# A change to a kernel

A Trainium2 kernel in raw Bass. Each change is traced through the code before it is run; then its result is given, and at the end why.

## The inputs

From the reference program:

~~~python
kernel_name = 'mk_vit_tower_postln_d1_tok_img1024_r4_6b3ebd'
~~~

The reference program's inputs, by name, type and shape:

~~~text
x: float32 [16, 3, 96, 96]
L0_tok_W_lin: float32 [256, 768]
L0_tok_b_lin: float32 [256]
L0_tok_class_token: float32 [1, 1, 256]
L0_tok_position_embeddings: float32 [1, 37, 256]
L0_attn_Wq: float32 [256, 1024]
L0_attn_Wk: float32 [256, 1024]
L0_attn_Wv: float32 [256, 512]
L0_attn_Wa: float32 [256, 8]
L0_attn_Wb: float32 [256, 8]
L0_attn_Wg: float32 [256, 512]
L0_attn_Wo: float32 [512, 256]
L0_attn_A_log: float32 [8]
L0_attn_dt_bias: float32 [8]
L0_attn_conv_q: float32 [1024, 4]
L0_attn_conv_k: float32 [1024, 4]
L0_attn_conv_v: float32 [512, 4]
L0_attn_o_norm_w: float32 [64]
L0_ffn_weight_q: int8 [256, 256]
L0_ffn_weight_scale: float32 [256]
L0_ffn_bias: float32 [256]
~~~

## The kernel

This version passes the check below. Parts that the changes do not touch are left out, as marked.

~~~python
from contextlib import ExitStack
import numpy as np
import concourse.bass as bass
from concourse import mybir
F32 = mybir.dt.float32
BF16 = mybir.dt.bfloat16
I8 = mybir.dt.int8
I32 = mybir.dt.int32
ALU = mybir.AluOpType
ACT = mybir.ActivationFunctionType
AX = mybir.AxisListType
P = 128
NSEQ, T, TP = 16, 37, 40
SEAT = 64
NCP = NSEQ // 2
ROWS = SEAT + TP
NTOK = NSEQ * T
HSEQ = NSEQ // 2
HTOK = HSEQ * T
D = 256
DC = D // P
NF = 6
NPATCH = T - 1
HPATCH = HSEQ * NPATCH
H, KD, VD = 8, 128, 64
NPAIR = H // 2
KS = 4
BL = 10
NB = TP // BL
CW = NCP * TP
EPS_NORM2 = 1e-12
EPS_RMS = 1e-5
EPS_LN = 1e-5
EPS_Q = 1e-6
MAGIC = 12582912.0
LOWM, LOWU = BL // 2, BL // 2 - 1
LOWN = (LOWM - 1) * LOWU
HIGHN = (BL - LOWM) * (BL - 1)
NR = LOWN + HIGHN
TRI = 2 * BL
QCOL = 488
GCOL = 384
PARA = 32
XPW = KS - 1 + NSEQ * TP
NC = 5
WARM = 8
# ... lines 47 to 53 stand in the diff
C_ME = C_IDB + CW
C_MD = C_ME + TP
# ... lines 56 to 62 stand in the diff
    return 0 if n < len(GROUPS[0]) else 1
def vit_layer(nc, xT, wlin, wq, wk, wv, wg, wab, wo, pos, vecs, taps, adt, onw, consts, sels, wffn, fvec, out):
    with ExitStack() as ctx:
        def sb(name, shape, dt=F32):
            return ctx.enter_context(nc.sbuf_tensor(name, shape, dt))
        def bank2(name):
            return ctx.enter_context(nc.psum_tensor(name, [P, 2, 512], F32))
        def sem(name):
            return ctx.enter_context(nc.semaphore(name))
        x_sb = sb("x_sb", [P, 2, NF, HPATCH])
        wlin_sb = sb("wlin_sb", [P, NF, D])
        cst = sb("cst", [P, C_END])
        pos_sb = sb("pos_sb", [P, DC, T])
        vec_sb = sb("vec_sb", [P, 2, DC])
        tap_sb = sb("tap_sb", [P, NPAIR * NC * KS])
        wab_sb = sb("wab_sb", [P, DC, 2 * H])
        adt_sb = sb("adt_sb", [PARA + H, 2])
        onw_sb = sb("onw_sb", [P, 1])
        wk_sb = sb("wk_sb", [P, NPAIR, DC, 2 * KD])
        wq_sb = sb("wq_sb", [P, NPAIR, DC, 2 * KD])
        wv_sb = sb("wv_sb", [P, NPAIR, DC, 2 * VD])
        wg_sb = sb("wg_sb", [P, NPAIR, DC, 2 * VD])
        wo_sb = sb("wo_sb", [P, NPAIR, D])
        wf8 = sb("wf8", [P, DC * D // 4], I32)
        wf = sb("wf", [P, DC, D], BF16)
        fv_sb = sb("fv_sb", [P, 2, D])
        idb16 = sb("idb16", [P, P], BF16)
        hT = sb("hT", [P, DC, NTOK])
        clsp = sb("clsp", [P, DC])
        posb = sb("posb", [P, DC, NPATCH])
        ebeta = sb("ebeta", [ROWS, NCP * H])
        ebeta1 = sb("ebeta1", [ROWS, NCP * H])
        rbeta = sb("rbeta", [ROWS, NCP * H])
        beta = sb("beta", [ROWS, NCP, H])
        expA = sb("expA", [PARA + H, 1])
        negA = sb("negA", [PARA + H, 1])
        zabs, zexp, zln, zpos, zsp = [sb(n, [PARA + H, HTOK]) for n in ("zabs", "zexp", "zln", "zpos", "zsp")]
        alpha = sb("alpha", [PARA + H, CW])
        rest = [sb(f"rest{j}", [PARA + H, CW]) for j in range(2)]
        mid = sb("mid", [PARA + H, CW], BF16)
        parts = sb("parts", [ROWS, 2, CW], BF16)
        sel32 = sb("sel32", [ROWS, H * ROWS])
        sel = sb("sel", [ROWS, H * ROWS], BF16)
        xp = [sb(f"xp{c}", [P, XPW]) for c in range(NC)]
        conv = [sb(f"conv{c}", [P, NTOK]) for c in range(NC)]
# ... lines 108 to 110 left out
        gateT = sb("gateT", [P, NPAIR, NTOK])
        dec = [sb(f"dec{h}", [ROWS, CW]) for h in range(2)]
        E = [[sb(f"E{p}{h}", [ROWS, NCP, 2, TP]) for h in range(2)] for p in range(2)]
        xgd = sb("xgd", [ROWS, 2 * NCP, BL])
        xgc = sb("xgc", [ROWS, 2 * NCP, BL])
        n2r = sb("n2r", [ROWS, 2 * NCP])
        n2 = sb("n2", [ROWS, 2 * NCP])
        rk2 = sb("rk2", [ROWS, 2 * NCP])
        cs = sb("cs", [ROWS, 2 * NCP])
        kn = [sb(f"kn{p}", [ROWS, 2 * NCP]) for p in range(2)]
        eq = sb("eq", [ROWS, 2, 2, NCP])
        half_c = sb("half_c", [ROWS, 2 * NCP])
        mhalf_c = sb("mhalf_c", [P, NCP])
        spr = [sb(f"spr{h}", [ROWS, NCP, NR]) for h in range(2)]
        tri = sb("tri", [ROWS, 2, NCP, BL])
        tric = sb("tric", [ROWS, 2, NCP, BL])
        tmp = sb("tmp", [ROWS, 2, NCP, BL])
        T0 = [sb(f"T0{h}", [ROWS, NCP, TP]) for h in range(2)]
        Zm = [sb(f"Zm{h}", [ROWS, NCP, TP]) for h in range(2)]
        Pm = [sb(f"Pm{h}", [ROWS, NCP, TP]) for h in range(2)]
        R = sb("R", [ROWS, NCP, 2, VD])
        W = [sb(f"W{h}", [ROWS, NCP, TP]) for h in range(2)]
        osb = [sb(f"osb{h}", [ROWS, NCP, VD]) for h in range(2)]
        osq = [sb(f"osq{h}", [ROWS, NCP, VD]) for h in range(2)]
        osum = [sb(f"osum{h}", [ROWS, NCP]) for h in range(2)]
        omean = [sb(f"omean{h}", [ROWS, NCP]) for h in range(2)]
        onrm = [sb(f"onrm{h}", [ROWS, NCP]) for h in range(2)]
        ogn = sb("ogn", [ROWS, NCP, 2, VD])
        OT = sb("OT", [P, NPAIR, NTOK])
        def tiles_in(flat, j=0):
            return flat[:, j * NT * D:(j + 1) * NT * D].rearrange("p (n d) -> p n d", d=D)
        h1, h1b = [tiles_in(x_sb[:, :, :, :].rearrange("p a f n -> p (a f n)"), j) for j in range(2)]
        hr = tiles_in(wlin_sb[:, :, :].rearrange("p f n -> p (f n)"))
        f2, x2 = [tiles_in(KQ[h][:, :, :, :].rearrange("p n x t -> p (n x t)")) for h in range(2)]
        hq = sb("hq", [P, NT, D], BF16)
        hqT = sb("hqT", [P, NT, DC, P], BF16)
        res = sb("res", [P, NT, D])
        st1 = sb("st1", [P, NT, 6])
        mv1 = sb("mv1", [P, NT, 2])
        rs1 = sb("rs1", [P, NT])
        amax = sb("amax", [P, NT])
        qs = sb("qs", [P, NT])
# ... lines 153 to 164 stand in the diff
        mask_d = cst[0:ROWS, C_MD:C_MD + TP]
        place = cst[0:ROWS, C_LOC:C_LOC + BL]
        def own_mask(b, r):
            return cst[r, C_DB + b * TP:C_DB + (b + 1) * TP]
        PA, PS, PR, PY = bank2("PA"), bank2("PS"), bank2("PR"), bank2("PY")
        PSN = PS[:, :, :].rearrange("p b n -> p (b n)").rearrange("p (n c) -> p n c", c=P)
        PYN = PY[:, :, :].rearrange("p b n -> p (b n)").rearrange("p (n c) -> p n c", c=P)
        SC = (PSN, PYN)
        XG = PR[0:ROWS, :, GCOL:GCOL + NCP * BL].rearrange("p h (n m) -> p h n m", m=BL)
        HOME = (PS, PY)
        PAN = PA[:, :, :].rearrange("p b n -> p (b n)").rearrange("p (n c) -> p n c", c=P)
        PX = [(PR[:, 0, :], PR[:, 1, :], PS[:, 0, :])[n // 2][0:rows_of(n), (n % 2) * D:(n % 2 + 1) * D] for n in range(NT)]
        PF = [(PY[:, 0, :], PY[:, 1, :], PS[:, 1, :])[n // 2][0:rows_of(n), (n % 2) * D:(n % 2 + 1) * D] for n in range(NT)]
        PQT = [PA[:, group_of(n), :].bitcast(BF16)[:, (n % 3) * DC * P:(n % 3 + 1) * DC * P]
               .rearrange("p (c t) -> p c t", c=DC)[:, :, 0:rows_of(n)] for n in range(NT)]
# ... lines 180 to 189 stand in the diff
        zeroed = sem("zeroed")
        warm_zeroed = sem("warm_zeroed")
        patch_done = sem("patch_done")
        h_step = sem("h_step")
        beta_done = sem("beta_done")
        alphaz_done = sem("alphaz_done")
        beta_act = sem("beta_act")
        alpha_act = sem("alpha_act")
        alpha_dve = sem("alpha_dve")
        beta_dve = sem("beta_dve")
        parts_step = sem("parts_step")
        proj_done = [sem(f"proj_done{c}") for c in range(NC)]
        xp_copied = [sem(f"xp_copied{c}") for c in range(NC)]
        gate_done = [sem(f"gate_done{x}") for x in range(2)]
        gate_silu = [sem(f"gate_silu{x}") for x in range(2)]
        conv0_made = [sem(f"conv0_made{c}") for c in range(NC)]
        conv_tap = [sem(f"conv_tap{c}") for c in range(NC)]
        silu_done = [sem(f"silu_done{c}") for c in range(NC)]
        sq_done = [sem(f"sq_done{h}") for h in range(2)]
        qnorm_done = [sem(f"qnorm_done{h}") for h in range(2)]
        eq_made = sem("eq_made")
        vtrans_done = [sem(f"vtrans_done{x}") for x in range(2)]
        r_made = [sem(f"r_made{x}") for x in range(2)]
        spread_a_done = [sem(f"spread_a_done{h}") for h in range(2)]
        decay_scanned = [sem(f"decay_scanned{h}") for h in range(2)]
        scores_done = [sem(f"scores_done{h}") for h in range(2)]
        e_made = [sem(f"e_made{h}") for h in range(2)]
        gather_done = [sem(f"gather_done{h}") for h in range(2)]
        blk_step = sem("blk_step")
        kn_made = sem("kn_made")
        xgc_made = sem("xgc_made")
        spread_made = [sem(f"spread_made{h}") for h in range(2)]
        rep_done = [sem(f"rep_done{h}") for h in range(2)]
        tri_step = sem("tri_step")
        t0_made = [sem(f"t0_made{h}") for h in range(2)]
        z_done = [sem(f"z_done{h}") for h in range(2)]
        p_done = [sem(f"p_done{h}") for h in range(2)]
        round_done = [sem(f"round_done{h}") for h in range(2)]
        z_masked = [sem(f"z_masked{h}") for h in range(2)]
        p_copied = [sem(f"p_copied{h}") for h in range(2)]
        o_done = [sem(f"o_done{h}") for h in range(2)]
        w_made = [sem(f"w_made{h}") for h in range(2)]
        osb_made = [sem(f"osb_made{h}") for h in range(2)]
        osq_made = [sem(f"osq_made{h}") for h in range(2)]
        o_step = [sem(f"o_step{h}") for h in range(2)]
        onrm_made = [sem(f"onrm_made{h}") for h in range(2)]
        ogn_made = [sem(f"ogn_made{h}") for h in range(2)]
        otrans_done = [sem(f"otrans_done{x}") for x in range(2)]
        ot_made = sem("ot_made")
        wo_ready = sem("wo_ready")
        ffn_weights_made = sem("ffn_weights_made")
# ... lines 241 to 246 stand in the diff
        q_step = [sem(f"q_step{g}") for g in range(2)]
        hr_made = sem("hr_made")
        hq_made = sem("hq_made")
        qT_done = sem("qT_done")
        hqT_made = sem("hqT_made")
        ffn_done = sem("ffn_done")
        scaled_made = sem("scaled_made")
        x2_made = [sem(f"x2_made{g}") for g in range(2)]
        ln2_step = [sem(f"ln2_step{g}") for g in range(2)]
        rs2_made = sem("rs2_made")
        nmr_made = sem("nmr_made")
        res_made = sem("res_made")
        late_res_made = sem("late_res_made")
        stored = sem("stored")
        block = ctx.enter_context(nc.Block())
        @block.sync
        def _(sp):
            for j in range(NF):
                sp.dma_start(x_sb[:, 0, j, :], xT[0, j]).then_inc(patch_loaded[j], 16)
                sp.dma_start(wlin_sb[:, j, :], wlin[j]).then_inc(patch_loaded[j], 16)
# ... lines 267 to 279 stand in the diff
            sp.dma_start(onw_sb[:, :], onw).then_inc(tail_loaded, 16)
            n0 = len(GROUPS[0])
            sp.wait_ge(res_made, n0)
            sp.dma_start(out[0:n0 * P, :].rearrange("(n p) d -> p n d", p=P), res[:, 0:n0, :]).then_inc(stored, 16)
            sp.wait_ge(late_res_made, 1)
            sp.dma_start(out[3 * P:4 * P, :], res[:, 3, :]).then_inc(stored, 16)
            sp.wait_ge(late_res_made, 2)
            sp.dma_start(out[4 * P:NTOK, :], res[0:TAIL, 4, :]).then_inc(stored, 16)
            sp.wait_ge(stored, 16 * 3)
        @block.gpsimd
        def _(gp):
            for c in range(NC):
                gp.memset(xp[c][:, :], 0.0).then_inc(zeroed, 1)
            gp.memset(alpha[:, :], 0.0).then_inc(zeroed, 1)
            gp.memset(parts[:, :, :], 0.0).then_inc(zeroed, 1)
            for h in range(2):
                gp.memset(KQ[h][:, :, :, T:], 0.0).then_inc(zeroed, 1)
                gp.memset(qsq[h][:, :, T:], 0.0).then_inc(zeroed, 1)
            gp.memset(vT[:, :].rearrange("p (n s) -> p n s", s=SEAT)[:, :, T:], 0.0).then_inc(zeroed, 1)
# ... lines 299 to 304 stand in the diff
            gp.wait_ge(cst_loaded, 16)
            gp.wait_ge(zeroed, ZEROED)
            def k_norm(v):
                gp.wait_ge(blk_step, 5 * v + 3)
                if v > 1:
                    gp.wait_ge(r_made[0], v - 1)
                    gp.wait_ge(r_made[1], v - 1)
                gp.tensor_tensor(kn[v % 2][:, :], n2[:, :], half_c[:, :], ALU.pow).then_inc(kn_made, 1)
            def o_scale(h, u):
                gp.wait_ge(o_step[h], 2 * u + 2)
                if u > 0:
                    gp.wait_ge(ogn_made[h], u)
                gp.tensor_tensor(onrm[h][:, :], omean[h][:, :], mhalf_c[0:ROWS, :], ALU.pow).then_inc(onrm_made[h], 1)
            def o_normed(h, u):
                gp.wait_ge(onrm_made[h], u + 1)
                gp.wait_ge(osb_made[h], u + 1)
                if u > 0:
                    gp.wait_ge(otrans_done[0], u)
                    gp.wait_ge(otrans_done[1], u)
                gp.tensor_tensor(ogn[:, :, h, :], osb[h][:, :, :], onrm[h][:, :].unsqueeze(2).broadcast_to([ROWS, NCP, VD]),
                                 ALU.mult).then_inc(ogn_made[h], 1)
            k_norm(0)
            k_norm(1)
            o_scale(1, 0)
            o_normed(1, 0)
            o_scale(0, 0)
            o_normed(0, 0)
            k_norm(2)
            k_norm(3)
            o_scale(0, 1)
            o_scale(1, 1)
            o_normed(0, 1)
            o_normed(1, 1)
            o_scale(0, 2)
            o_scale(1, 2)
            o_normed(0, 2)
            o_normed(1, 2)
            o_scale(0, 3)
            o_scale(1, 3)
# ... lines 344 to 354 stand in the diff
                gp.tensor_tensor(h1b[0:r, n, :], h1[0:r, n, :], fv_sb[0:r, 1, :], ALU.add).then_inc(h1b_made, 1)
            def residual(n):
# ... lines 357 to 370 stand in the diff
            act.dma_start(vec_sb[:, :, :], vecs).then_inc(small_loaded, 16)
            act.dma_start(wab_sb[:, :, :], wab).then_inc(small_loaded, 16)
            act.dma_start(adt_sb[:, :], adt).then_inc(small_loaded, 16)
            act.dma_start(tap_sb[:, :], taps).then_inc(small_loaded, 16)
            def copy_xp(c, half, w):
                if w > 0:
                    act.wait_ge(conv_tap[c], 3 * w)
                dst = xp[c][:, KS - 1:XPW].rearrange("p (n t) -> p n t", t=TP)
                act.wait_ge(proj_done[c], 2 * w + half + 1)
                act.activation(dst[:, half * HSEQ:(half + 1) * HSEQ, 0:T],
                               PA[:, half, 0:HTOK].rearrange("p (n t) -> p n t", t=T),
                               ACT.Copy).then_inc(xp_copied[c], 1)
            def tap0(c, w):
                act.wait_ge(xp_copied[c], 2 * w + 2)
                if w > 0:
                    act.wait_ge(silu_done[c], w)
                j = (w * NC + c) * KS
                act.activation(conv[c][:, :].rearrange("p (n t) -> p n t", t=T),
                               xp[c][:, 0:NSEQ * TP].rearrange("p (n t) -> p n t", t=TP)[:, :, 0:T], ACT.Copy,
                               scale=tap_sb[:, j:j + 1]).then_inc(conv0_made[c], 1)
            def silu(c, w):
                act.wait_ge(conv_tap[c], 3 * w + 3)
                src = conv[c][:, :].rearrange("p (n t) -> p n t", t=T)
                if c < 4:
                    if w > 0:
                        act.wait_ge(scores_done[c // 2], w)
                    dst = KQ[c // 2][:, :, c % 2, 0:T]
                else:
                    if w > 0:
                        act.wait_ge(vtrans_done[0], w)
                        act.wait_ge(vtrans_done[1], w)
                    dst = vT[:, :].rearrange("p (n s) -> p n s", s=SEAT)[:, :, 0:T]
                act.activation(dst, src, ACT.Silu).then_inc(silu_done[c], 1)
            def square_q(h, v):
                act.wait_ge(silu_done[2 * h + 1], v + 1)
                if v > 0:
                    act.wait_ge(qnorm_done[h], v)
                act.activation(qsq[h][:, :, 0:T], KQ[h][:, :, 1, 0:T], ACT.Square).then_inc(sq_done[h], 1)
            def gate(half, p):
                act.wait_ge(gate_done[half], p + 1)
                act.activation(gateT[:, p, half * HTOK:(half + 1) * HTOK], PA[:, half, 0:HTOK],
                               ACT.Silu).then_inc(gate_silu[half], 1)
            def copy_p(h, u):
# ... lines 414 to 416 left out
                act.activation(Pm[h][:, :, :].rearrange("p n t -> p (n t)"), HOME[h][0:ROWS, 1, 0:NCP * TP],
                               ACT.Copy).then_inc(p_copied[h], 1)
# ... lines 419 to 423 left out
            def copy_o(h, u):
# ... lines 425 to 427 left out
                act.activation(osb[h][:, :, :].rearrange("p n v -> p (n v)"), HOME[h][0:ROWS, 1, :], ACT.Copy).then_inc(osb_made[h], 1)
            def softplus_abs():
                act.wait_ge(alphaz_done, 1)
                act.activation(zabs[:, :], PY[0:PARA + H, 0, 0:HTOK], ACT.Abs, bias=adt_sb[:, 1:2]).then_inc(alpha_act, 1)
            def softplus_log():
# ... lines 433 to 435 left out
                act.activation(zln[:, :], zexp[:, :], ACT.Ln, bias=1.0).then_inc(alpha_act, 1)
# ... lines 437 to 446 left out
            act.wait_ge(zeroed, ZEROED)
# ... lines 448 to 528 left out
            copy_xp(3, 1, 3)
            tap0(3, 3)
            tap0(2, 3)
            copy_xp(4, 0, 2)
            copy_xp(4, 1, 2)
            tap0(4, 2)
            copy_p(0, 1)
            silu(1, 3)
            copy_p(1, 1)
            copy_xp(4, 0, 3)
            silu(4, 2)
            copy_xp(4, 1, 3)
            gate(1, 0)
            tap0(4, 3)
            gate(0, 0)
            square_o(1, 1)
            square_o(0, 1)
            gate(1, 1)
            silu(3, 3)
            copy_o(1, 1)
            square_q(0, 3)
            gate(1, 2)
            copy_o(0, 1)
            silu(2, 3)
            copy_p(1, 2)
            gate(0, 1)
            silu(0, 3)
            square_q(1, 3)
            copy_p(0, 2)
            gate(0, 2)
            silu(4, 3)
            square_o(1, 2)
            copy_o(1, 2)
            square_o(0, 2)
            copy_o(0, 2)
            copy_p(1, 3)
            copy_p(0, 3)
            gate(1, 3)
            square_o(0, 3)
            copy_o(0, 3)
            square_o(1, 3)
            copy_o(1, 3)
# ... lines 571 to 605 stand in the diff
            dve.wait_ge(small_loaded, 16 * 5)
            for m in range(DC):
                dve.tensor_scalar(posb[:, m, :], pos_sb[:, m, 1:T], vec_sb[:, 0, m:m + 1], None, ALU.add).then_inc(h_step, 1)
            dve.tensor_tensor(clsp[:, :], vec_sb[:, 1, :], pos_sb[:, :, 0], ALU.add).then_inc(h_step, 1)
            dve.wait_ge(zeroed, ZEROED)
            dve.wait_ge(h_step, 3)
            hv = hT[:, :, :].rearrange("p c (n t) -> p c n t", t=T)
            for m in range(DC):
                dve.tensor_copy(hv[:, m, :, 0], clsp[:, m:m + 1].broadcast_to([P, NSEQ])).then_inc(h_step, 1)
            for half in range(2):
                for m in range(DC):
                    dve.wait_ge(patch_done, half * DC + m + 1)
                    src = (PA, PS)[m][:, half, 0:HPATCH].rearrange("p (n t) -> p n t", t=NPATCH)
                    dve.tensor_tensor(hv[:, m, half * HSEQ:(half + 1) * HSEQ, 1:T], src,
                                      posb[:, m:m + 1, :].broadcast_to([P, HSEQ, NPATCH]),
                                      ALU.add).then_inc(h_step, 1)
            def tap(c, j, w):
                if j == 1:
                    dve.wait_ge(conv0_made[c], w + 1)
                else:
                    dve.wait_ge(conv_tap[c], 3 * w + j - 1)
                i = (w * NC + c) * KS + j
                y_c = conv[c][:, :].rearrange("p (n t) -> p n t", t=T)
                dve.scalar_tensor_tensor(y_c, xp[c][:, j:j + NSEQ * TP].rearrange("p (n t) -> p n t", t=TP)[:, :, 0:T],
                                         tap_sb[:, i:i + 1], y_c, ALU.mult, ALU.add).then_inc(conv_tap[c], 1)
            def softplus_max():
                dve.wait_ge(alpha_act, 2)
                dve.tensor_scalar(zpos[:, :], PY[0:PARA + H, 0, 0:HTOK], adt_sb[:, 1:2], 0.0, ALU.add, ALU.max).then_inc(alpha_dve, 1)
            def softplus_sum():
                dve.wait_ge(alpha_act, 4)
                dve.wait_ge(alpha_dve, 2)
                dve.tensor_tensor(zsp[:, :], zln[:, :], zpos[:, :], ALU.add).then_inc(alpha_dve, 1)
            def make_beta():
                dve.wait_ge(beta_act, 1)
                dve.tensor_scalar(ebeta1[:, :], ebeta[:, :], 1.0, None, ALU.add).then_inc(beta_dve, 1)
                dve.wait_ge(beta_dve, 1)
                dve.reciprocal(rbeta[:, :], ebeta1[:, :]).then_inc(beta_dve, 1)
                dve.wait_ge(beta_dve, 2)
                dve.tensor_scalar(beta[:, :, :].rearrange("p n h -> p (n h)"), rbeta[:, :], 2.0, None, ALU.mult).then_inc(beta_dve, 1)
            def split_alpha():
                dve.wait_ge(sel_loaded, 16)
                dve.tensor_copy(sel[:, :], sel32[:, :]).then_inc(parts_step, 1)
                dve.wait_ge(alpha_act, 5)
# ... lines 649 to 651 left out
                dve.tensor_tensor(rest[0][:, :], alpha[:, :], parts[0:n, 0, :], ALU.subtract).then_inc(parts_step, 1)
# ... lines 653 to 656 left out
                dve.tensor_tensor(rest[1][:, :], rest[0][:, :], mid[:, :], ALU.subtract).then_inc(parts_step, 1)
                dve.wait_ge(parts_step, 6)
                dve.tensor_copy(parts[0:n, 1, :], rest[1][:, :]).then_inc(parts_step, 1)
            def scan(h, v):
# ... lines 661 to 665 left out
                dve.tensor_tensor_scan(dec[h][:, :], PR[0:ROWS, h, 0:CW], idb, 0.0,
                                       ALU.mult, ALU.add).then_inc(decay_scanned[h], 1)
# ... lines 668 to 677 left out
            def block_scales(v):
# ... lines 679 to 685 left out
                dve.tensor_reduce(n2r[:, :], xgd[:, :, :], AX.X, ALU.add).then_inc(blk_step, 1)
# ... lines 687 to 690 left out
            def scaled_block(v):
                b = 5 * v
                dve.wait_ge(blk_step, b + 3)
                dve.reciprocal(rk2[:, :], n2[:, :]).then_inc(blk_step, 1)
# ... lines 695 to 737 left out
            def sub_difference(m, v):
                dve.wait_ge(tri_step, v * TRI + 2 * (BL - m))
                dve.tensor_tensor(tri[:, :, :, 0:m], tri[:, :, :, 0:m], tmp[:, :, :, 0:m], ALU.subtract).then_inc(tri_step, 1)
# ... lines 741 to 754 left out
            def rhs(half, v):
# ... lines 756 to 760 left out
                n = slice(half * NCP // 2, (half + 1) * NCP // 2)
# ... lines 762 to 770 left out
            def w_round(h, j, u):
# ... lines 772 to 775 left out
                dve.tensor_tensor(W[h][:, :, :], Pm[h][:, :, :],
                                  HOME[h][0:ROWS, 0, 0:NCP * TP].rearrange("p (n t) -> p n t", t=TP),
                                  ALU.subtract).then_inc(w_made[h], 1)
            def o_norm(h, u):
# ... lines 780 to 782 left out
                dve.tensor_reduce(osum[h][:, :], osq[h][:, :, :], AX.X, ALU.add).then_inc(o_step[h], 1)
                dve.wait_ge(o_step[h], 2 * u + 1)
                dve.wait_ge(eq_made, u + 1)
                dve.scalar_tensor_tensor(omean[h][:, :], osum[h][:, :], 1.0 / VD, eq[:, u % 2, h, :],
                                         ALU.mult, ALU.add).then_inc(o_step[h], 1)
# ... lines 788 to 1008 left out
            sub_difference(6, 3)
            sub_product(5, 3)
            sub_difference(5, 3)
            w_round(0, 2, 2)
            sub_product(4, 3)
            gated(0)
            sub_difference(4, 3)
            w_round(1, 2, 2)
            sub_product(3, 3)
            sub_difference(3, 3)
            sub_product(2, 3)
            sub_difference(2, 3)
            sub_product(1, 3)
            sub_difference(1, 3)
            sub_end(3)
            expand(1, 3)
            expand(0, 3)
            q_norm(3)
            o_norm(0, 2)
            rhs(1, 3)
            z_masked_out(1, 3)
            z_masked_out(0, 3)
            w_round(0, 0, 3)
            rhs(0, 3)
            w_round(1, 0, 3)
            o_norm(1, 2)
            w_round(0, 1, 3)
            gated(1)
            w_round(1, 1, 3)
            w_round(0, 2, 3)
            ffn_weights()
            w_round(1, 2, 3)
            o_norm(0, 3)
            o_norm(1, 3)
            gated(2)
            gated(3)
            def bank_full(n):
                return min(n // 2 * 2 + 2, NT)
            def moments(g, norm, step):
                st, mv = ((st1, mv1), (st2, mv2))[norm]
                k = len(GROUPS[g])
                t = slice(GROUPS[g][0], GROUPS[g][-1] + 1)
                for i, n in enumerate(GROUPS[g]):
# ... lines 1052 to 1069 stand in the diff
                    r = rows_of(n)
                    dve.wait_ge(h1_made, n + 1)
                    dve.tensor_reduce(amax[0:r, n:n + 1], h1[0:r, n, :], AX.X, ALU.max, apply_absolute_value=True).then_inc(q_step[g], 1)
                dve.wait_ge(q_step[g], len(GROUPS[g]))
                dve.tensor_scalar(qs[:, t], amax[:, t], EPS_Q, 1.0 / 127.0, ALU.max, ALU.mult).then_inc(q_step[g], 1)
                dve.wait_ge(q_step[g], len(GROUPS[g]) + 1)
                dve.reciprocal(rqs[:, t], qs[:, t]).then_inc(q_step[g], 1)
            def clip(g):
                for n in GROUPS[g]:
                    dve.wait_ge(qT_done, GROUPS[g][-1] + 1)
                    dve.tensor_scalar(hqT[:, n, :, 0:rows_of(n)], PQT[n], -128.0, 127.0, ALU.max, ALU.min).then_inc(hqT_made, 1)
            def scaled(g):
                for n in GROUPS[g]:
                    r = rows_of(n)
                    dve.wait_ge(ffn_done, min(bank_full(n), GROUPS[g][-1] + 1))
                    dve.scalar_tensor_tensor(f2[0:r, n, :], PF[n], qs[0:r, n:n + 1], fv_sb[0:r, 0, :],
                                             ALU.mult, ALU.mult).then_inc(scaled_made, 1)
            def residuals():
                for n in GROUPS[1]:
                    r = rows_of(n)
                    dve.wait_ge(scaled_made, n + 1)
                    dve.wait_ge(h1b_made, n + 1)
                    dve.tensor_tensor(x2[0:r, n, :], f2[0:r, n, :], h1b[0:r, n, :], ALU.add).then_inc(x2_made[1], 1)
            def stats2(g):
                for i, n in enumerate(GROUPS[g]):
                    r = rows_of(n)
                    dve.wait_ge(x2_made[g], i + 1)
                    dve.bn_stats(st2[0:r, n, :], x2[0:r, n, :]).then_inc(ln2_step[g], 1)
                moments(g, 1, ln2_step)
            def late_norm2():
                dve.wait_ge(rs2_made, 2)
                for n in GROUPS[1]:
                    r = rows_of(n)
# ... lines 1103 to 1121 stand in the diff
            pe.wait_ge(warm_zeroed, 1)
            for i in range(WARM):
                pe.matmul((PY, PR, PS, PA)[i // 2][:, i % 2, :], warm[:, 0:P], warm[:, :], start=True, stop=True)
            for half in range(2):
                for j in range(NF):
                    if half == 0:
                        pe.wait_ge(patch_loaded[j], 32)
                    else:
                        pe.wait_ge(late_patch_loaded[j], 16)
                    for m in range(DC):
                        mm = pe.matmul((PA, PS)[m][:, half, 0:HPATCH], wlin_sb[:, j, m * P:(m + 1) * P],
                                       x_sb[:, half, j, :], start=(j == 0), stop=(j == NF - 1))
                        if j == NF - 1:
                            mm.then_inc(patch_done, 1)
            read = {}
            def take(bank, sem, value):
                if bank in read:
                    pe.wait_ge(*read[bank])
                read[bank] = (sem, value)
# ... lines 1141 to 1154 stand in the diff
                                   hT[:, k, half * HTOK:(half + 1) * HTOK], start=(k == 0), stop=(k == DC - 1))
                mm.then_inc(gate_done[half], 1)
            def alpha_of():
                for par in range(2):
                    for c in range(DC):
                        mm = pe.matmul(PY[par * PARA:par * PARA + H, 0, 0:HTOK], wab_sb[:, c, 0:H],
                                       hT[:, c, :].rearrange("p (n x t) -> p n x t", x=2, t=T)[:, :, par, :],
                                       start=(c == 0), stop=(c == DC - 1))
                mm.then_inc(alphaz_done, 1)
            def beta_of():
                for n in range(NCP):
                    for s in range(2):
                        for c in range(DC):
                            at = (2 * n + s) * T
                            mm = pe.matmul(PR[s * SEAT:s * SEAT + T, 0, n * H:(n + 1) * H], hT[:, c, at:at + T], wab_sb[:, c, H:2 * H],
                                           start=(c == 0), stop=(c == DC - 1))
                mm.then_inc(beta_done, 1)
            def spread_alpha(h, v):
                if v > 0:
                    pe.wait_ge(parts_step, 7)
                    pe.wait_ge(tri_step, v * TRI - 2)
                    pe.wait_ge(eq_made, v)
                else:
                    pe.wait_ge(cst_loaded, 16)
                    pe.wait_ge(sel_loaded, 16)
                    pe.wait_ge(alpha_act, 5)
                    pe.wait_ge(beta_act, 1)
                at = (2 * v + h) * ROWS
                if v == 0:
                    n = PARA + H
                    mm = pe.matmul(PR[0:ROWS, h, 0:CW], sel32[0:n, at:at + ROWS], alpha[:, :], start=True, stop=True)
                else:
                    for j in range(2):
                        mm = pe.matmul(PR[0:ROWS, h, 0:CW], sel[:, at:at + ROWS], parts[:, j, :], start=(j == 0), stop=(j == 1))
                mm.then_inc(spread_a_done[h], 1)
            def scores(h, v):
                pe.wait_ge(silu_done[2 * h], v + 1)
                pe.wait_ge(silu_done[2 * h + 1], v + 1)
                if v == 0:
                    pe.wait_ge(alpha_dve, 2)
                take(("home", h, 0), e_made[h], v + 1)
                take(("home", h, 1), e_made[h], v + 1)
# ... lines 1197 to 1209 left out
            def replicate(h, v):
                pe.wait_ge(spread_made[h], 2 * v + 2)
                for s in range(2):
                    r = slice(s * SEAT, s * SEAT + TP)
# ... lines 1214 to 1222 left out
            def gather(h, v):
                pe.wait_ge(e_made[h], v + 1)
                for b in range(NB):
                    for s in range(2):
                        r = slice(s * SEAT, s * SEAT + TP)
# ... lines 1228 to 1230 left out
            def z_product(h, u):
                pe.wait_ge(t0_made[h], u + 1)
                take(("home", h, 0), z_masked[h], u + 1)
                for n in range(NCP):
                    for s in range(2):
                        r = slice(s * SEAT, s * SEAT + TP)
# ... lines 1237 to 1239 left out
            def p_product(h, u):
                pe.wait_ge(t0_made[h], u + 1)
                take(("home", h, 1), p_copied[h], u + 1)
                for n in range(NCP):
                    for s in range(2):
                        r = slice(s * SEAT, s * SEAT + TP)
# ... lines 1246 to 1248 left out
            def inverse_round(h, j, u):
# ... lines 1250 to 1256 left out
                for n in range(NCP):
                    for s in range(2):
                        r = slice(s * SEAT, s * SEAT + TP)
                        mm = pe.matmul(HOME[h][r, 0, n * TP:(n + 1) * TP], Zm[h][r, n, :], moving[r, n, :], start=True, stop=True)
                mm.then_inc(round_done[h], 1)
            def output(h, u):
# ... lines 1263 to 1266 left out
                for n in range(NCP):
                    for s in range(2):
                        r = slice(s * SEAT, s * SEAT + TP)
# ... lines 1270 to 1278 left out
            def first_out(n):
                t = slice(n * P, n * P + rows_of(n))
                pe.wait_ge(wo_ready, 1)
                pe.wait_ge(ot_made, 2)
                pe.wait_ge(tri_step, NPAIR * TRI - 2)
                pe.wait_ge(eq_made, NPAIR)
                if n == NT - 1:
                    pe.wait_ge(w_made[0], 3 * NPAIR)
# ... lines 1287 to 1290 left out
            def third_out(n):
                t = slice(n * P, n * P + rows_of(n))
                pe.wait_ge(ot_made, 3)
                pe.matmul(PX[n], OT[:, 2, t], wo_sb[:, 2, :], start=False, stop=False)
            def last_out(n):
                t = slice(n * P, n * P + rows_of(n))
                pe.wait_ge(ot_made, 4)
                pe.matmul(PX[n], OT[:, 3, t], wo_sb[:, 3, :], start=False, stop=(n % 2 == 1 or n == NT - 1)).then_inc(x1_done, 1)
# ... lines 1299 to 1470 left out
            def q_trans(n):
                r = rows_of(n)
                pe.wait_ge(hq_made, n + 1)
                for c in range(DC):
                    mm = pe.transpose(PQT[n][:, c, :], hq[0:r, n, c * P:(c + 1) * P], idb16[0:r, 0:r])
                mm.then_inc(qT_done, 1)
            def ffn(n):
# ... lines 1478 to 1480 left out
                for c in range(DC):
                    mm = pe.matmul(PF[n], hqT[:, n, c, 0:rows_of(n)], wf[:, c, :], start=(c == 0), stop=(c == DC - 1))
                mm.then_inc(ffn_done, 1)
            pe.wait_ge(ffn_weights_made, 2)
            for g in range(2):
                for n in GROUPS[g]:
                    q_trans(n)
                for n in GROUPS[g]:
# ... lines 1489 to 1512 left out
def by_pair(w, width):
    return w.reshape(DC, P, NPAIR, width).transpose(2, 1, 0, 3)
def kernel(**inputs):
# ... lines 1516 to 1523 left out
    ck = g("attn_conv_k").reshape(NPAIR, 2, KD, KS)
    cq = g("attn_conv_q").reshape(NPAIR, 2, KD, KS)
    cv = g("attn_conv_v").reshape(NPAIR, 2 * VD, KS)
# ... lines 1527 to 1531 left out
    arrays = {
        "xT": x, "wlin": wlin,
        "wq": by_pair(g("attn_Wq"), 2 * KD), "wk": by_pair(g("attn_Wk"), 2 * KD),
        "wv": by_pair(g("attn_Wv"), 2 * VD), "wg": by_pair(g("attn_Wg"), 2 * VD), "wab": wab,
        "wo": g("attn_Wo").reshape(NPAIR, P, D).transpose(1, 0, 2), "pos": pos, "vecs": vecs,
# ... lines 1537 to 1550 left out
~~~

## The check

Each version is built for the chip and then run in the instruction-level simulator with its race detector on. The run must end, and the outputs must be finite and agree with the reference within bounds. A version can fail by a data race, a semaphore race, a deadlock, NaN or inf, wrong values, a read of memory that it has not written, or a refusal by the build. The simulator fills memory that was never written with NaN and refuses most reads of bytes that still belong to an earlier tile. The race detector takes semaphore waits and drains, with what follows from them, as order. Queue order serves between TensorE's matmuls and transposes, except in the row-tile case below; on another engine it does not order a compute instruction's write after an earlier compute instruction's read, whatever the distance. It also counts as data races, when nothing orders them, two engines on one PSUM bank and 32-partition quadrant, reads included; two matmuls from different row tiles of one tiling mode into one bank and quadrant; and two Pool instructions in which different Q7 cores both read or both write the same 16 partitions, the cores being counted from each operand's start partition. A wait on an engine's compute instruction covers its earlier compute instructions. Most reads of SBUF or PSUM bytes last written under another tensor's name are refused, padding included.

## Change 1, to the kernel above

~~~diff
--- before.py
+++ after.py
@@ -47,7 +47,6 @@
 NT = 5
 TAIL = NTOK - (NT - 1) * P
 GROUPS = ((0, 1, 2), (3, 4))
-LN_STEPS = tuple(2 * len(g) + 1 for g in GROUPS)
 Q_STEPS = tuple(len(g) + 2 for g in GROUPS)
 C_ID = 0
 C_IDB = C_ID + P
@@ -56,7 +55,7 @@
 C_LOC = C_MD + TP
 C_DB = C_LOC + BL
 C_END = C_DB + NB * TP
-ZEROED = NC + 2 + 4 + 1 + 6
+ZEROED = NC + 2 + 4 + 1 + 7
 def rows_of(n):
     return P if n < NT - 1 else TAIL
 def group_of(n):
@@ -153,12 +152,13 @@
         rqs = sb("rqs", [P, NT])
         st2 = sb("st2", [P, NT, 6])
         mv2 = sb("mv2", [P, NT, 2])
-        ve = sb("ve", [P, 2, NT])
         rs2 = sb("rs2", [P, NT])
         nm1 = sb("nm1", [P, NT])
         nmr = sb("nmr", [P, NT])
         warm = sb("warm", [P, 512], BF16)
         ones = sb("ones", [P, 1])
+        eps_c = sb("eps_c", [P, 1])
+        sd = sb("sd", [P, 2, NT])
         ident = cst[:, C_ID:C_ID + P]
         idb = cst[0:ROWS, C_IDB:C_IDB + CW]
         mask_e = cst[0:ROWS, C_ME:C_ME + TP]
@@ -180,10 +180,11 @@
         small_loaded = sem("small_loaded")
         cst_loaded = sem("cst_loaded")
         sel_loaded = sem("sel_loaded")
-        wk_loaded = [sem(f"wk_loaded{p}") for p in range(NPAIR)]
-        wq_loaded = [sem(f"wq_loaded{p}") for p in range(NPAIR)]
-        wv_loaded = [sem(f"wv_loaded{p}") for p in range(NPAIR)]
-        wg_loaded = [sem(f"wg_loaded{p}") for p in range(NPAIR)]
+        wk_loaded = sem("wk_loaded")
+        wq_loaded = sem("wq_loaded")
+        wv_loaded = sem("wv_loaded")
+        wg_loaded = sem("wg_loaded")
+        pair_loaded = [sem(f"pair_loaded{p}") for p in range(1, NPAIR)]
         tail_loaded = sem("tail_loaded")
         patch_loaded = [sem(f"patch_loaded{j}") for j in range(NF)]
         late_patch_loaded = [sem(f"late_patch_loaded{j}") for j in range(NF)]
@@ -241,6 +242,7 @@
         x1_done = sem("x1_done")
         ln1_step = [sem(f"ln1_step{g}") for g in range(2)]
         rs1_made = sem("rs1_made")
+        sd_made = [sem(f"sd_made{g}") for g in range(2)]
         nm1_made = sem("nm1_made")
         h1_made = sem("h1_made")
         h1b_made = sem("h1b_made")
@@ -267,13 +269,13 @@
             for j in range(NF):
                 sp.dma_start(x_sb[:, 1, j, :], xT[1, j]).then_inc(late_patch_loaded[j], 16)
             for p in range(NPAIR):
-                sp.dma_start(wk_sb[:, p, :, :], wk[p]).then_inc(wk_loaded[p], 16)
-                sp.dma_start(wq_sb[:, p, :, :], wq[p]).then_inc(wq_loaded[p], 16)
-                sp.dma_start(wv_sb[:, p, :, :], wv[p]).then_inc(wv_loaded[p], 16)
+                sp.dma_start(wk_sb[:, p, :, :], wk[p]).then_inc(pair_loaded[p - 1] if p else wk_loaded, 16)
+                sp.dma_start(wq_sb[:, p, :, :], wq[p]).then_inc(pair_loaded[p - 1] if p else wq_loaded, 16)
+                sp.dma_start(wv_sb[:, p, :, :], wv[p]).then_inc(pair_loaded[p - 1] if p else wv_loaded, 16)
                 if p == 0:
                     sp.dma_start(cst[:, :], consts).then_inc(cst_loaded, 16)
                     sp.dma_start(sel32[:, :], sels).then_inc(sel_loaded, 16)
-                sp.dma_start(wg_sb[:, p, :, :], wg[p]).then_inc(wg_loaded[p], 16)
+                sp.dma_start(wg_sb[:, p, :, :], wg[p]).then_inc(pair_loaded[p - 1] if p else wg_loaded, 16)
             sp.dma_start(wo_sb[:, :, :], wo).then_inc(tail_loaded, 16)
             sp.dma_start(wf8[:, :], wffn).then_inc(tail_loaded, 16)
             sp.dma_start(fv_sb[:, :, :], fvec.unsqueeze(0).broadcast_to([P, 2, D])).then_inc(tail_loaded, 16)
@@ -299,6 +301,7 @@
             gp.memset(half_c[:, :], 0.5).then_inc(zeroed, 1)
             gp.memset(mhalf_c[:, :], -0.5).then_inc(zeroed, 1)
             gp.memset(ones[:, :], 1.0).then_inc(zeroed, 1)
+            gp.memset(eps_c[:, :], EPS_LN).then_inc(zeroed, 1)
             gp.memset(mv1[:, :, :], 0.0).then_inc(zeroed, 1)
             gp.memset(mv2[:, :, :], 0.0).then_inc(zeroed, 1)
             gp.memset(amax[:, :], 1.0).then_inc(zeroed, 1)
@@ -344,11 +347,6 @@
             o_normed(0, 3)
             o_normed(1, 3)
             gp.wait_ge(tail_loaded, 16 * 4)
-            def deviation(g, norm):
-                step, rs, made = ((ln1_step, rs1, rs1_made), (ln2_step, rs2, rs2_made))[norm]
-                t = slice(GROUPS[g][0], GROUPS[g][-1] + 1)
-                gp.wait_ge(step[g], LN_STEPS[g])
-                gp.tensor_tensor(rs[:, t], ve[:, norm, t], mhalf_c[:, 0:len(GROUPS[g])], ALU.pow).then_inc(made, 1)
             def with_bias(n):
                 gp.wait_ge(h1_made, n + 1)
                 r = rows_of(n)
@@ -357,14 +355,10 @@
                 gp.wait_ge(scaled_made, n + 1)
                 gp.wait_ge(h1b_made, n + 1)
                 gp.tensor_tensor(x2[:, n, :], f2[:, n, :], h1b[:, n, :], ALU.add).then_inc(x2_made[0], 1)
-            deviation(0, 0)
-            deviation(1, 0)
             for n in range(NT):
                 with_bias(n)
             for n in GROUPS[0]:
                 residual(n)
-            deviation(0, 1)
-            deviation(1, 1)
         @block.scalar
         def _(act):
             act.dma_start(pos_sb[:, :, :], pos).then_inc(small_loaded, 16)
@@ -571,35 +565,36 @@
             gate(0, 3)
             def norm1(n):
                 act.wait_ge(nm1_made, group_of(n) + 1)
+                if n == 2:
+                    act.wait_ge(ln1_step[1], 1)
                 r = rows_of(n)
                 act.activation(h1[0:r, n, :], PX[n], ACT.Identity, bias=nm1[0:r, n:n + 1],
                                scale=rs1[0:r, n:n + 1]).then_inc(h1_made, 1)
+            def deviation(g, norm):
+                step, mv = ((ln1_step, mv1), (ln2_step, mv2))[norm]
+                t = slice(GROUPS[g][0], GROUPS[g][-1] + 1)
+                act.wait_ge(step[g], 2 * len(GROUPS[g]))
+                act.activation(sd[:, norm, t], mv[:, t, 1], ACT.Sqrt, bias=eps_c[:, 0:1]).then_inc(sd_made[g], 1)
             def rounded(n):
                 g, r = group_of(n), rows_of(n)
                 act.wait_ge(q_step[g], Q_STEPS[g])
                 act.activation(hr[0:r, n, :], h1[0:r, n, :], ACT.Copy, bias=MAGIC, scale=rqs[0:r, n:n + 1]).then_inc(hr_made, 1)
-            def integers(n):
-                r = rows_of(n)
-                act.wait_ge(hr_made, n + 1)
-                act.activation(hq[0:r, n, :], hr[0:r, n, :], ACT.Copy, bias=-MAGIC).then_inc(hq_made, 1)
             def norm2(n):
                 act.wait_ge(nmr_made, 1)
                 act.activation(res[:, n, :], x2[:, n, :], ACT.Identity, bias=nmr[:, n:n + 1],
                                scale=rs2[:, n:n + 1]).then_inc(res_made, 1)
+            deviation(0, 0)
+            for n in GROUPS[0]:
+                norm1(n)
+            deviation(1, 0)
+            for n in GROUPS[1]:
+                norm1(n)
             for n in range(NT):
-                norm1(n)
-            rounded(0)
-            rounded(1)
-            integers(0)
-            rounded(2)
-            integers(1)
-            integers(2)
-            rounded(3)
-            rounded(4)
-            integers(3)
-            integers(4)
+                rounded(n)
+            deviation(0, 1)
             for n in GROUPS[0]:
                 norm2(n)
+            deviation(1, 1)
         @block.vector
         def _(dve):
             dve.memset(warm[:, :], 0.0).then_inc(warm_zeroed, 1)
@@ -1052,18 +1047,23 @@
                     r = rows_of(n)
                     dve.wait_ge(step[g], i + 1)
                     dve.bn_aggr(mv[0:r, n, :], st[0:r, n, :]).then_inc(step[g], 1)
-                dve.wait_ge(step[g], 2 * k)
-                dve.tensor_scalar(ve[:, norm, t], mv[:, t, 1], EPS_LN, None, ALU.add).then_inc(step[g], 1)
             def stats(g):
                 for n in GROUPS[g]:
                     r = rows_of(n)
                     dve.wait_ge(x1_done, bank_full(n))
                     dve.bn_stats(st1[0:r, n, :], PX[n]).then_inc(ln1_step[g], 1)
-                moments(g, 0, ln1_step)
+            def inverted(g, norm, rs, made):
+                t = slice(GROUPS[g][0], GROUPS[g][-1] + 1)
+                dve.wait_ge(sd_made[g], norm + 1)
+                dve.reciprocal(rs[:, t], sd[:, norm, t]).then_inc(made, 1)
             def centre(g, mv, rs, nm, made, done):
                 t = slice(GROUPS[g][0], GROUPS[g][-1] + 1)
                 dve.wait_ge(made, g + 1)
                 dve.scalar_tensor_tensor(nm[:, t], mv[:, t, 0], -1.0, rs[:, t], ALU.mult, ALU.mult).then_inc(done, 1)
+            def integers(n):
+                r = rows_of(n)
+                dve.wait_ge(hr_made, n + 1)
+                dve.tensor_scalar(hq[0:r, n, :], hr[0:r, n, :], MAGIC, None, ALU.subtract).then_inc(hq_made, 1)
             def q_scale(g):
                 t = slice(GROUPS[g][0], GROUPS[g][-1] + 1)
                 for n in GROUPS[g]:
@@ -1103,19 +1103,30 @@
                     dve.tensor_scalar(res[0:r, n, :], x2[0:r, n, :], mv2[0:r, n, 0:1], rs2[0:r, n:n + 1],
                                       ALU.subtract, ALU.mult).then_inc(late_res_made, 1)
             stats(0)
+            moments(0, 0, ln1_step)
             stats(1)
+            inverted(0, 0, rs1, rs1_made)
             centre(0, mv1, rs1, nm1, rs1_made, nm1_made)
+            moments(1, 0, ln1_step)
+            inverted(1, 0, rs1, rs1_made)
             centre(1, mv1, rs1, nm1, rs1_made, nm1_made)
             q_scale(0)
+            integers(0)
+            integers(1)
+            integers(2)
             q_scale(1)
             clip(0)
+            integers(3)
+            integers(4)
             scaled(0)
             clip(1)
             stats2(0)
             scaled(1)
+            inverted(0, 1, rs2, rs2_made)
+            centre(0, mv2, rs2, nmr, rs2_made, nmr_made)
             residuals()
-            centre(0, mv2, rs2, nmr, rs2_made, nmr_made)
             stats2(1)
+            inverted(1, 1, rs2, rs2_made)
             late_norm2()
         @block.tensor
         def _(pe):
@@ -1141,14 +1152,20 @@
             w_of = ((wk_sb, wk_loaded, 0), (wq_sb, wq_loaded, 0), (wk_sb, wk_loaded, 1), (wq_sb, wq_loaded, 1), (wv_sb, wv_loaded, 0))
             def project(c, half, w):
                 wt, landed, h = w_of[c]
-                pe.wait_ge(landed[w], 16)
+                if w == 0:
+                    pe.wait_ge(landed, 16)
+                else:
+                    pe.wait_ge(pair_loaded[w - 1], 64)
                 take(("PA", half), xp_copied[c], 2 * w + half + 1)
                 for k in range(DC):
                     mm = pe.matmul(PA[:, half, 0:HTOK], wt[:, w, k, h * KD:(h + 1) * KD],
                                    hT[:, k, half * HTOK:(half + 1) * HTOK], start=(k == 0), stop=(k == DC - 1))
                 mm.then_inc(proj_done[c], 1)
             def gates(half, p):
-                pe.wait_ge(wg_loaded[p], 16)
+                if p == 0:
+                    pe.wait_ge(wg_loaded, 16)
+                else:
+                    pe.wait_ge(pair_loaded[p - 1], 64)
                 take(("PA", half), gate_silu[half], p + 1)
                 for k in range(DC):
                     mm = pe.matmul(PA[:, half, 0:HTOK], wg_sb[:, p, k, :],
~~~

### Trace

1. Hunks in the diff's order.
   - `LN_STEPS` is removed; `ZEROED` goes from a last term of 6 to 7.
   - `ve` [P,2,NT] is removed; `eps_c` [P,1] and `sd` [P,2,NT] are added.
   - The weight semaphores become four single ones plus `pair_loaded` for pairs 1 to 3. `sd_made[2]` is added.
   - The SP loads increment the new semaphores.
   - GpSimd gains `memset(eps_c, EPS_LN)` and loses four `deviation` calls.
   - ScalarE gains `deviation` (Sqrt) and a wait in `norm1` for n == 2, loses `integers`, and has a new order.
   - VectorE drops the `ve` op, gains `inverted` and `integers`, and has a new order.
   - `project` and `gates` on TensorE wait on the new semaphores.

2. Does ZEROED match the memsets? xp gives 5, alpha and parts 2, KQ and qsq 4, vT 1, making 12. half_c, mhalf_c, ones, eps_c, mv1, mv2 and amax give 7. The sum is 19, and `NC + 2 + 4 + 1 + 7` is 19. `act.wait_ge(zeroed, ZEROED)` precedes the tail on ScalarE, so `eps_c` and the zeros of mv1 and mv2 are there before `deviation` reads them. `mhalf_c` still serves `o_scale`.

3. Can a weight wait be met early now that four loads share a semaphore? For p = 1, wk, wq, wv and wg each add 16 to `pair_loaded[0]`: 64. `project(c, half, 1)` waits `pair_loaded[0]` at 64, the whole sum. For p = 3 the index is 2 on both sides. The Trainium skill's DMA page warns that intermediate values of a shared semaphore do not say which bytes landed; here only the full total is awaited. For p = 0, each of the four has its own semaphore and a wait of 16. SP issues all these loads with no wait printed among them, so the larger wait cannot block its own loads.

4. Layernorm 1, group 0. `stats(0)` makes three increments of `ln1_step[0]`, and `moments(0, 0, ln1_step)` three more: 6. `deviation(0, 0)` waits for 2*3 = 6. It reads `mv1[:, 0:3, 1]`, [P,3], and writes `sd[:, 0, 0:3]`, [P,3], with the [P,1] bias `eps_c`. All are SBUF operands, legal for ScalarE. `sd_made[0]` becomes 1; `inverted(0, 0, ...)` waits for norm+1 = 1, and `rs1_made` becomes 1. `centre(0)` waits for g+1 = 1 and raises `nm1_made` to 1.

5. Group 1. Two bn_stats and two bn_aggr give 4, and `deviation(1, 0)` waits for 4. TAIL is 592 - 512 = 80, so partitions 80 to 127 of `mv1[:, 4, :]` hold the memset zeros. Sqrt(0 + 1e-5) is finite and non-zero, so the reciprocal there is finite. `sd_made[1]`, `rs1_made` and `nm1_made` reach 1, 2 and 2.

6. Does ScalarE's earlier `norm1` collide with VectorE in PSUM? PX[0] and PX[1] lie in PR bank 0, PX[2] and PX[3] in PR bank 1, PX[4] in PS bank 0. `norm1(0)` and `norm1(1)` follow `nm1_made` 1, issued after both bn_stats of bank 0. `norm1(2)` reads PR bank 1, which bn_stats of n = 3 also reads. VectorE has `stats(1)` before `centre(0)`, and `ln1_step[1] >= 1` is exactly bn_stats(3); a wait on the centre also covers it. The bn_stats of n = 4 is in PS bank 0, whose ScalarE reader `norm1(4)` needs `nm1_made` 2. On the TensorE side, bn_stats(2) waits `bank_full(2)` = 4, so both halves of PR bank 1 are written, while n = 4 waits 5. No pair is left unordered.

7. Could the new queue orders form a cycle? VectorE runs stats(0), moments, stats(1), then waits for `sd_made[0]`; ScalarE's `deviation(0,0)` needs only what precedes that. ScalarE's norm1(0..2) need `nm1_made` 1 and `ln1_step[1]` 1. VectorE then runs moments(1) and waits for `sd_made[1]`; ScalarE reaches `deviation(1,0)` after norm1(2), with its inputs at 4. Next, norm1(3) and norm1(4) need `nm1_made` 2, which VectorE makes before `q_scale(0)`.

8. Quantising. `q_scale(0)` needs h1_made 1 to 3 and raises `q_step[0]` to 3+2 = 5 = Q_STEPS[0]. `rounded(0..2)` run, and `integers(0..2)` wait for hr_made 1, 2, 3. `q_scale(1)` follows and gives 4, letting `rounded(3)` and `rounded(4)` run. `clip(0)` needs qT_done 3, from hq_made 3. TensorE's printed loop transposes all of group 0 and goes on to the group's second loop before group 1's transposes, which need hq_made 4 and 5. VectorE reaches `integers(3)` after `clip(0)`, before `scaled(0)`; the left-out waits inside `ffn` are unchanged, as is the clip/scaled/clip order. No cycle appears.

9. Did moving `integers` drop ordering that ScalarE supplied? `q_trans` writes PA, formerly read by ScalarE gates. `hq_made` now comes from VectorE, whose instruction waited on `hr_made`, a ScalarE increment behind all gates. The order follows transitively. `hr - MAGIC` is fp32 in SBUF, giving integers that bf16 holds; rows 0:80 for n = 4 match the transpose's read.

10. Layernorm 2. `stats2(0)` brings `ln2_step[0]` to 6; ScalarE, past `rounded(4)`, runs `deviation(0,1)` into `sd[:, 1, 0:3]`, and `sd_made[0]` becomes 2. `inverted(0,1)` waits for 2. `nmr_made` 1 lets norm2(0..2) go; `stats2(1)` then gives 4 and ScalarE's last `deviation(1,1)` raises `sd_made[1]` to 2. `inverted(1,1)` makes `rs2_made` 2, which `late_norm2` waits for. The norm 0 and norm 1 slots of `sd` are distinct, so no slot is rewritten.

11. GpSimd's lost waits: `with_bias` follows `h1_made`, and `h1_made` descends from the same statistics. `residual` waits on `scaled_made` and `h1b_made`, and `fv_sb` stays behind `tail_loaded` at 64. The values are right: (var + eps)^-0.5 equals 1 / sqrt(var + eps). SBUF growth is a few bytes, and the semaphore count falls.

12. Forecast: no fault is met in the printed lines. The riskiest new access is `norm1(2)` on PR bank 1 beside bn_stats(3), closed by `act.wait_ge(ln1_step[1], 1)` and by the issue of `stats(1)` before `centre(0)`. The remaining doubt lies in unprinted TensorE lines. The version should pass.

Verdict before the run: it passes the check (chance of passing: 88 in 100).

### Result

The version passed the check.

## Why change 1 passed

A near version failed with a data race:

~~~text
PsumBankConflict: PSUM bank conflict (core 0): Activation READ(PR) and the earlier DVE READ(PR) both use PSUM bank 5, partitions 0-31, and nothing orders them: the earlier instruction is DVE instruction #303 and engine Activation is only synchronized with DVE instructions through #302.
Prior Instruction I-1405 : DVE BNStats wait:S[x1_done]>=4 out=[dt.float32@st1_set+18:[[30, 128], [1, 6]]] in=[dt.float32@PR_set+768:[[1024, 128], [1, 256]]]  update:S[ln1_step1]++1
[cut]
~~~

From that version to this one:

~~~diff
--- before.py
+++ after.py
@@ -566,4 +566,6 @@
             def norm1(n):
                 act.wait_ge(nm1_made, group_of(n) + 1)
+                if n == 2:
+                    act.wait_ge(ln1_step[1], 1)
                 r = rows_of(n)
                 act.activation(h1[0:r, n, :], PX[n], ACT.Identity, bias=nm1[0:r, n:n + 1],
@@ -1051,5 +1053,4 @@
                     dve.wait_ge(x1_done, bank_full(n))
                     dve.bn_stats(st1[0:r, n, :], PX[n]).then_inc(ln1_step[g], 1)
-                moments(g, 0, ln1_step)
             def inverted(g, norm, rs, made):
                 t = slice(GROUPS[g][0], GROUPS[g][-1] + 1)
@@ -1103,7 +1104,9 @@
                                       ALU.subtract, ALU.mult).then_inc(late_res_made, 1)
             stats(0)
+            moments(0, 0, ln1_step)
+            stats(1)
             inverted(0, 0, rs1, rs1_made)
             centre(0, mv1, rs1, nm1, rs1_made, nm1_made)
-            stats(1)
+            moments(1, 0, ln1_step)
             inverted(1, 0, rs1, rs1_made)
             centre(1, mv1, rs1, nm1, rs1_made, nm1_made)
~~~

The place most easily broken is PR's second bank, which `PX[2]` and `PX[3]` share. `norm1(2)` on ScalarE reads it while VectorE's `bn_stats` of tile 3 reads it too, and a PSUM skill page counts two reads by different engines on one bank and quadrant as a collision.

The near version's message names that pair: an Activation READ(PR) against `BNStats` with `in=[dt.float32@PR_set+768...`, output `st1_set+18` (3 × 6, so tile 3), `update:S[ln1_step1]++1`. Activation was synchronized only with DVE instructions through #302, and this one is #303. There `stats(1)` stood after `centre(0, ...)`, so the `nm1_made` that releases `norm1(2)` covered nothing of group 1.

In the passing version two things order the pair. `if n == 2: act.wait_ge(ln1_step[1], 1)` waits for group 1's first increment, which is tile 3's `bn_stats`. Also `stats(1)` is issued before `centre(0, ...)`, and a wait on an engine's compute instruction covers its earlier compute instructions, by the check's rule. Either suffices by that rule. With `stats(1)` moved up, the new wait is already met when `nm1_made` releases `norm1(2)`. Tile 4's `PX[4]` lies in PS and its `norm1` waits for `nm1_made` 2.

On a chip. No chip run of this version is shown, and a pass in the simulator leaves that open.

The trace in hindsight. The forecast was right. Step 6 decided it: it named bank, pair, wait and issue order, the same pair the near version's message gives. Step 1's list matches the diff, with four `deviation` calls lost on GpSimd; step 2's 12 + 7 = 19, step 3's 64 and steps 4 to 10's waits recount. Step 8 leaned on left-out waits inside `ffn`, and said so; the pass settles that no cycle arises there in the simulator, and that the shared `pair_loaded` raises no semaphore race.

To carry over. When statistics of one group move relative to another engine's normalising of the previous group, map each tile to its PSUM bank and check that reads of a shared bank by two engines are ordered by a wait.
